# A change to a kernel

A Trainium2 kernel in raw Bass for eight cores. Each change is traced through the code before it is run; then its result is given, and at the end why.

## The inputs

From the reference program:

~~~python
kernel_name = 'mk_sandwich_d1_jaxref_1024_862c37'
def setup_inputs(seed: int = 0):
    np.random.seed(seed)
    _w = jnp.asarray
    def _L0_attn_setup():
        import jax, jax.numpy as jnp
        import numpy as np
        B, T = (4, 4096)
        D_MODEL, N_HEADS = (1024, 16)
        N_SINKS, WINDOW = (4, 512)
        D_HEAD = D_MODEL // N_HEADS
        key = jax.random.key(seed)
        k1, k2, k3, k4, k5 = jax.random.split(key, 5)
        s = D_MODEL ** (-0.5)
        x = jax.random.normal(k1, (B, T, D_MODEL), dtype=jnp.float32)
        Wq = jax.random.normal(k2, (D_MODEL, D_MODEL), dtype=jnp.float32) * s
        Wk = jax.random.normal(k3, (D_MODEL, D_MODEL), dtype=jnp.float32) * s
        Wv = jax.random.normal(k4, (D_MODEL, D_MODEL), dtype=jnp.float32) * s
        Wo = jax.random.normal(k5, (D_MODEL, D_MODEL), dtype=jnp.float32) * s
        return {'x': x, 'Wq': Wq, 'Wk': Wk, 'Wv': Wv, 'Wo': Wo}
    _L0_attn_in = _L0_attn_setup()
    def _L0_ffn_setup():
        import jax, jax.numpy as jnp
        import numpy as np
        def _bitlinear(x, w_latent):
            scale = jax.lax.stop_gradient(jnp.clip(jnp.mean(jnp.abs(w_latent), axis=1, keepdims=True), 1e-05, None))
            tern = jnp.clip(jnp.round(w_latent / scale), -1.0, 1.0)
            w = w_latent + jax.lax.stop_gradient(tern - w_latent)
            return x @ (w * scale).T
        key = jax.random.key(seed)
        ks = jax.random.split(key, 6)
        dim, hidden, rank = (1024, 4096, 16)
        B, S = (4, 4096)
        x = jax.random.normal(ks[0], (B, S, dim), dtype=jnp.float32)
        w_fc = 0.02 * jax.random.normal(ks[1], (hidden, dim), dtype=jnp.float32)
        w_proj = 0.02 * jax.random.normal(ks[2], (dim, hidden), dtype=jnp.float32)
        u = 0.02 * jax.random.normal(ks[3], (hidden, rank), dtype=jnp.float32)
        v = 0.02 * jax.random.normal(ks[4], (rank, dim), dtype=jnp.float32)
        fast_b = jax.random.normal(ks[5], (rank, rank), dtype=jnp.float32)
        gate = jnp.float32(0.05)
        return {'x': x, 'fast_b': fast_b, 'w_fc': w_fc, 'w_proj': w_proj, 'u': u, 'v': v, 'gate': gate}
    _L0_ffn_in = _L0_ffn_setup()
    _d = {
        "L0_attn_x": _L0_attn_in["x"],
        "L0_attn_Wq": _L0_attn_in["Wq"],
        "L0_attn_Wk": _L0_attn_in["Wk"],
        "L0_attn_Wv": _L0_attn_in["Wv"],
        "L0_attn_Wo": _L0_attn_in["Wo"],
        "L0_ffn_fast_b": _L0_ffn_in["fast_b"],
        "L0_ffn_w_fc": _L0_ffn_in["w_fc"],
        "L0_ffn_w_proj": _L0_ffn_in["w_proj"],
        "L0_ffn_u": _L0_ffn_in["u"],
        "L0_ffn_v": _L0_ffn_in["v"],
        "L0_ffn_gate": _L0_ffn_in["gate"],
    }
    _x0 = _d["L0_attn_x"]
    _d["L0_attn_x"] = jax.random.normal(jax.random.fold_in(jax.random.key(seed), 1), (2, 16384, 1024), dtype=_x0.dtype)
    del _x0
    return _d
~~~

## The kernel

This version passes the check below. Parts that the changes do not touch are left out, as marked.

~~~python
import numpy as np
from contextlib import ExitStack
import concourse.bass as bass
import concourse.mybir as mybir
from concourse.bass_utils import run_bass_kernel_spmd
F32 = mybir.dt.float32
BF16 = mybir.dt.bfloat16
FP8 = mybir.dt.float8e4
AF = mybir.ActivationFunctionType
ALU = mybir.AluOpType
AX = mybir.AxisListType
B, T, D = 2, 16384, 1024
HF, R = 4096, 16
NH, DH, SINKS, WIN, CTX = 16, 64, 4, 512, 516
CPB = 4
ACT_TOT = 516
ACT0 = T - ACT_TOT
NACT = ACT_TOT // CPB
NIN = ACT0 // CPB
TOK = NIN + NACT
EPS = 1e-5
NEG = -1.0e9
TT = 512
NTILE = TOK // TT
NSUB = TT // 128
NI = TOK // 128
ROWB = TOK - 256
DCN = D // 128
HCN = HF // 128
OCN = D // 128
NFU = HF // 128
NPU = OCN * 4
NUNIT = NFU + NPU
GRP = 4
NSLOT = 9
AHEAD = 7
NG = 6
GROWS = [128, 128, 128, 128, 128, 5]
CA, CB, CS, CN = 512, 640, 641, 645
T_QUAD = NG + 1
QSTEPS = 17
T_LAST = T_QUAD + 4 * QSTEPS
T_WO = T_LAST + 3
T_NORM = T_WO + 4
STEP_S = {3: 0, 8: 1, 11: 2, 14: 3}
STEP_T = {4: 0, 9: 1, 12: 2, 15: 3}
STEP_O = {7: 0, 10: 1, 13: 2, 16: 3}
def fc_step(j, hc):
    return 4 + 16 * (j - 1) + hc // 4
def proj_step(j, s, half):
    return s if j == 0 else 4 + 16 * (j - 1) + 8 + 2 * s + half
def build_nc():
    nc = bass.Bass("TRN2", target_bir_lowering=False)
    DI = lambda n, s: nc.dram_tensor(n, s, F32, kind="ExternalInput")
    t_x = DI("x", [TOK, D])
    t_ctx = DI("ctx", [CN, D])
    t_mw = DI("mw", [128, WIN])
    t_ms = DI("ms", [NH, SINKS])
    t_cvec = DI("cvec", [128, 8])
    t_id = DI("ident", [128, 128])
# ... lines 61 to 70 left out
    t_xa = nc.dram_tensor("xa", [NACT, D], F32, kind="Internal")
    t_out = nc.dram_tensor("out", [TOK, D], F32, kind="ExternalOutput")
    with ExitStack() as octx:
        sbuf = lambda n, s, dt: octx.enter_context(nc.sbuf_tensor(n, s, dt))
        s_fc = sbuf("Sfc", [128, DCN * HF], BF16)
        s_pj = sbuf("Spj", [128, HCN * D], FP8)
        hsc2 = sbuf("hsc2", [128, NFU], F32)
        oscb = sbuf("oscb", [128, D], F32)
        cvec = sbuf("cvecs", [128, 8], F32)
        identb = sbuf("identb", [128, 128], BF16)
# ... lines 81 to 99 left out
        with ExitStack() as pctx:
            psb = lambda n, s, dt: pctx.enter_context(nc.sbuf_tensor(n, s, dt))
# ... lines 102 to 112 left out
        with ExitStack() as actx:
            asb = lambda n, s, dt: actx.enter_context(nc.sbuf_tensor(n, s, dt))
            ctxT = asb("ctxT", [128, DCN * CN + 2], BF16)
            wsl = [asb(f"wsl{i}", [128, DCN * 256], BF16) for i in range(2)]
            QA = asb("QA", [128, 256], BF16)
            QB = asb("QB", [128, DCN * NH], BF16)
            KS = asb("KS", [128, DCN * SINKS], BF16)
            VS = asb("VS", [SINKS, D], BF16)
            mask = asb("mask", [128, WIN], BF16)
            msB = asb("msB", [NH, SINKS], F32)
            OT = asb("OT", [128, DCN * NACT + 2], BF16)
            ast6 = asb("ast6", [128, 12], F32)
            amv = asb("amv", [128, 16], F32)
            alv = asb("alv", [128, 8], F32)
            ars = asb("ars", [128, 8], F32)
            nmx = asb("nmx", [128, 4], F32)
            sB = asb("sB", [NH, 2 * SINKS], F32)
            pB = asb("pB", [NH, SINKS], BF16)
            pBT = asb("pBT", [SINKS, NH], BF16)
            with ExitStack() as lctx:
                lsb = lambda n, s, dt: lctx.enter_context(
                    nc.sbuf_tensor(n, s, dt))
                lrow = lsb("lrow", [128, D], F32)
                lnb = lsb("lnb", [128, D], BF16)
            with ExitStack() as kctx:
                ksb = lambda n, s, dt: kctx.enter_context(
                    nc.sbuf_tensor(n, s, dt))
                KT = ksb("KT", [128, 2 * WIN], BF16)
                Vt = ksb("Vt", [128, 4 * 256], BF16)
                Pb = ksb("Pb", [128, CTX], BF16)
                PT = ksb("PT", [128, 640], BF16)
            with ExitStack() as yctx:
                yB = yctx.enter_context(nc.sbuf_tensor("yB", [1, D], F32))
        fcb = [octx.enter_context(nc.psum_tensor(f"fcb{i}", [128, 512], F32))
               for i in range(3)]
        pjp = octx.enter_context(nc.psum_tensor("pjp", [128, 1024], F32))
        xp = octx.enter_context(nc.psum_tensor("xp", [128, 1024], F32))
        pt = octx.enter_context(nc.psum_tensor("pt", [128, 1024], BF16))
        pjb = [pjp[:, 0:512], pjp[:, 512:1024]]
        xh = [xp[:, 0:512], xp[:, 512:1024]]
        held = [xh[0], xh[1], fcb[0][:], fcb[1][:]]
        tbank = [b.bitcast(BF16) for b in pjb]
        xb = [b.bitcast(BF16) for b in xh]
        v3 = lambda t, w: t[:].rearrange("p (c t) -> p c t", t=w)
        sfc3 = v3(s_fc, HF)
# ... lines 158 to 170 left out
        def spj_cols(n):
            q, k = divmod(n - NFU, 4)
            return s_pj[:].rearrange("p (c o) -> p c o", o=D)[
                :, 8 * k:8 * k + 8, q * 128:q * 128 + 128]
        sem = lambda n: octx.enter_context(nc.semaphore(n))
# ... lines 176 to 179 left out
        d_idf = sem("d_idf")
        d_x0 = [sem("d_x00"), sem("d_x01")]
        d_stg = [sem(f"d_stg{i}") for i in range(NSLOT)]
        d_tr = [sem(f"d_tr{i}") for i in range(3)]
        d_xs = [sem("d_xs0"), sem("d_xs1")]
        d_xt = [sem("d_xt0"), sem("d_xt1")]
        d_xr = [sem("d_xr0"), sem("d_xr1")]
        d_out = [sem("d_out0"), sem("d_out1")]
        d_row = sem("d_row")
        d_msk = sem("d_msk")
        d_wt = [sem("d_wt0"), sem("d_wt1")]
        d_act = sem("d_act")
        d_xaw = sem("d_xaw")
        a_fbg = sem("a_fbg")
        p_g = sem("p_g")
        a_g = sem("a_g")
        a_abs = sem("a_abs")
        v_thr = sem("v_thr")
        v_us = sem("v_us")
        p_ut = sem("p_ut")
        a_ut = sem("a_ut")
        v_ab = sem("v_ab")
        p_lr = sem("p_lr")
        v_lr = sem("v_lr")
        p_un = sem("p_un")
# ... lines 205 to 211 left out
        v_lnr = sem("v_lnr")
        p_lt = sem("p_lt")
        a_lt = sem("a_lt")
        p_k = sem("p_k")
        a_k = sem("a_k")
        p_q = sem("p_q")
        a_q = sem("a_q")
        p_v = sem("p_v")
        a_v = sem("a_v")
        p_s = sem("p_s")
        v_mx = sem("v_mx")
        a_e = sem("a_e")
        v_pn = sem("v_pn")
        p_t = sem("p_t")
        a_t = sem("a_t")
        p_o = sem("p_o")
        a_o = sem("a_o")
        p_bt = sem("p_bt")
        a_bt = sem("a_bt")
        p_bo = sem("p_bo")
        a_bo = sem("a_bo")
        p_wo = sem("p_wo")
        a_wo = sem("a_wo")
        v_att = sem("v_att")
        p_fc = sem("p_fc")
        a_rl = sem("a_rl")
        v_r2 = sem("v_r2")
# ... lines 239 to 250 left out
        v_own = sem("v_own")
        a_own = sem("a_own")
        block = octx.enter_context(nc.Block())
        @block.sync
        def _(sync):
            def wload(n):
                m = n - NSLOT
                if m >= 0:
                    sync.wait_ge(v_ab, m + 1)
                    if m < NFU:
                        sync.dma_start_transpose(
                            sfc3[:, :, m * 128:m * 128 + 128], tern[m % 3][:]
                        ).then_inc(d_tr[m % 3], 16)
                if n < NFU:
                    src = t_wfc[n * 128:(n + 1) * 128, :]
                else:
                    q, k = divmod(n - NFU, 4)
                    src = t_wpj[q * 128:(q + 1) * 128, k * D:(k + 1) * D]
                sync.dma_start(stg[n % NSLOT][:], src).then_inc(
                    d_stg[n % NSLOT], 16)
            def load(dst, i, landed):
                if i >= NI - 2:
                    sync.wait_ge(d_xaw, 32)
                if i == NI - 1:
                    sync.dma_start(dst[:], t_xa[0:128, :]).then_inc(landed,
                                                                    16)
                    return
                sync.dma_start(dst[:], t_x[i * 128:(i + 1) * 128, :]
                               ).then_inc(landed, 16)
                if i == NI - 2:
                    sync.wait_ge(landed, 16 * (i // 2 + (landed is not
                                                         d_xs[0])))
                    sync.dma_start(dst[0:1, :], t_xa[128:129, :]
                                   ).then_inc(landed, 16)
            def after_norm1(i):
                if i >= NI:
                    return
                sync.wait_ge(v_xn, i + 1)
                if i % NSUB == 0:
                    sync.wait_ge(p_fc, HCN * (i // NSUB))
                s = i % NSUB
                sync.dma_start_transpose(
                    xnT3[:, :, s * 128:s * 128 + 128], xn[i % 2][:]
                ).then_inc(d_xt[i % 2], 16)
                if i + 2 < NI:
                    load(xs[i % 2], i + 2, d_xs[i % 2])
            def after_norm2(i):
                sync.wait_ge(v_out, i + 1)
                sync.dma_start(t_out[i * 128:(i + 1) * 128, :], yy[i % 2][:]
                               ).then_inc(d_out[i % 2], 16)
                if i + 2 < NI:
                    load(xr[i % 2], i + 2, d_xr[i % 2])
            load(xs[0], 0, d_xs[0])
            wload(0)
            load(xs[1], 1, d_xs[1])
            wload(1)
            wload(2)
            sync.dma_start(x0[0], t_x[256:384, :]).then_inc(d_x0[0], 16)
            wload(3)
            sync.dma_start(us[:], t_u[:, :]).then_inc(d_us, 16)
            sync.dma_start(x0[1], t_x[384:512, :]).then_inc(d_x0[1], 16)
            for n in range(4, 7):
                wload(n)
            sync.dma_start(identf[:], t_id[:, :]).then_inc(d_idf, 16)
            sync.wait_ge(v_xn, 1)
            wload(7)
            sync.wait_ge(v_xn, 2)
            for n in range(8, NUNIT):
                wload(n)
            sync.wait_ge(v_ab, NUNIT - 2)
            load(xs[0], 4, d_xs[0])
            sync.wait_ge(v_ab, NUNIT - 1)
            load(xs[1], 5, d_xs[1])
            sync.wait_ge(v_ab, NUNIT)
            load(xr[0], 0, d_xr[0])
            load(xr[1], 1, d_xr[1])
            for j in range(NTILE):
                i = NSUB * j
                if j > 0:
                    after_norm2(i - 1)
                after_norm1(i + 4)
                after_norm2(i)
                after_norm1(i + 5)
                after_norm2(i + 1)
                after_norm1(i + 6)
                after_norm1(i + 7)
                after_norm2(i + 2)
            after_norm2(NI - 1)
            sync.wait_ge(d_out[0], 16 * (NI // 2))
            sync.wait_ge(d_out[1], 16 * (NI // 2))
        @block.gpsimd
        def _(gp):
            def rows(g):
                if g > 0:
                    gp.wait_ge(v_lnr, g)
                gp.dma_start(lrow[0:GROWS[g], :],
                             t_ctx[g * 128:g * 128 + GROWS[g], :]
                             ).then_inc(d_row, 16)
            def weights(m, src):
                gp.dma_start(wsl[m % 2][:], src).then_inc(d_wt[m % 2], 16)
            piece = lambda t, q: t[q * 128:(q + 1) * 128, :]
            gp.dma_start(identb[:], t_id[:, :]).then_inc(d_cst, 16)
            gp.wait_ge(p_un, NPU)
            rows(0)
# ... lines 355 to 359 left out
            weights(1, piece(t_wq, 0))
            for g in range(3, NG):
                rows(g)
            for q in range(4):
                gp.wait_ge(p_k, 2 * q + 2)
                weights(3 * q + 2, piece(t_wv, q))
                gp.wait_ge(p_q, q + 1)
                weights(3 * q + 3, piece(t_wk, q + 1) if q < 3 else
                        piece(t_wo, 0))
                gp.wait_ge(p_v, 2 * q + 2)
                weights(3 * q + 4, piece(t_wq, q + 1) if q < 3 else
                        piece(t_wo, 1))
            gp.dma_start(xA, t_ctx[CA:CA + 128, :]).then_inc(d_act, 16)
# ... lines 373 to 383 left out
        def _(te):
            def turn(i):
                te.wait_ge(v_xn, i + 1)
                if i > 0:
                    te.wait_ge(a_xt, i)
                if i == 2:
                    te.wait_ge(a_ut, 1)
                for dc in range(DCN):
                    tr = te.transpose(pt[:, dc * 128:dc * 128 + 128],
                                      xn[i % 2][:, dc * 128:dc * 128 + 128],
                                      identb[:])
                tr.then_inc(p_xt, 1)
            def fc(j, hc):
# ... lines 397 to 399 left out
                elif n > 2:
                    te.wait_ge(v_r2, n - 2 - HCN)
                if j == 0:
                    te.wait_ge(d_tr[hc % 3], 16 * (hc // 3 + 1))
# ... lines 404 to 412 left out
            def proj_part(i, half, lo, hi, dst):
                j, s = divmod(i, NSUB)
                for hc in range(lo, hi):
                    if s == 0 and half == 0 and j == 0:
                        te.wait_ge(a_r2, hc + 1)
                    elif s == 0 and half == 0:
                        te.wait_ge(v_r2, HCN * (j - 1) + hc + 1)
                    mm = te.matmul(
                        dst,
# ... lines 422 to 426 left out
            def proj(i, half):
                n = 2 * i + half
                if i < NSUB:
                    if i > 1:
                        te.wait_ge(v_y, n - 3)
                    proj_part(i, 1, 0, HCN, pjb[i % 2]).then_inc(p_pj, 2)
                    return
                te.wait_ge(v_y, n - 1)
                proj_part(i, half, 0, HCN, pjb[half]).then_inc(p_pj, 1)
            def ut(g):
                te.wait_ge(v_us, g + 1)
                te.wait_ge(a_xt, NSUB if g > 0 else 2)
                if g > 0:
                    te.wait_ge(a_ut, g)
                for k in range(GRP):
                    c = ((g % 2) * GRP + k) * R
                    tr = te.transpose(pt[0:16, k * 128:k * 128 + 128],
                                      usd[:, c:c + R], identb[:])
                tr.then_inc(p_ut, 1)
            def low_rank(n):
                g, k = divmod(n, GRP)
                c = ((g % 2) * GRP + k) * 128
                te.wait_ge(a_ut, g + 1)
                for half in range(2):
                    if n > 0:
                        te.wait_ge(v_lr, 2 * (n - 1) + half + 1)
                    te.matmul(xh[half], uTs[0:16, c:c + 128],
                              gfold[0:16, half * 512:half * 512 + 512],
                              start=True, stop=True).then_inc(p_lr, 1)
            def unit(n):
                if n > NFU + 1:
                    te.wait_ge(a_ev, n - NFU - 1)
                te.wait_ge(v_ab, n + 1)
                for blk in range(DCN):
                    cols = slice(blk * 128, blk * 128 + 128)
                    mm = te.transpose(tbank[n % 2][:, cols],
                                      tern[n % 3][:, cols], identb[:])
                mm.then_inc(p_un, 1)
            def out_scale(q):
                if q == 0:
                    te.wait_ge(d_idf, 16)
                    te.wait_ge(a_rl, HCN)
                if q == 4:
                    te.wait_ge(a_osc, 1)
                te.wait_ge(v_thr, NFU // GRP + q + 1)
                te.matmul(fcb[2][:, (q % 4) * 128:(q % 4) * 128 + 128],
                          thr[:, NFU + q:NFU + q + 1].broadcast_to((128, 128)),
                          identf[:], start=True, stop=True).then_inc(p_osc, 1)
            def wt(m):
                te.wait_ge(d_wt[m % 2], 16 * (m // 2 + 1))
                return wsl[m % 2]
            def ln_turn(g):
# ... lines 479 to 482 left out
                elif g == 1:
                    te.wait_ge(v_y, 3)
                else:
                    te.wait_ge(a_lt, g - 1)
                for dc in range(DCN):
                    tr = te.transpose(xb[g % 2][:, dc * 128:dc * 128 + n],
                                      lnb[0:n, dc * 128:dc * 128 + 128],
                                      identb[0:n, 0:n])
                tr.then_inc(p_lt, 1)
            def keys(q, k):
                w = wt(3 * q)
                if k == 0:
                    if q == 0:
                        te.wait_ge(a_lt, NG)
                    else:
                        te.wait_ge(a_t, 4 * q)
                elif q > 0:
                    te.wait_ge(a_o, 2 * q)
                for dc in range(DCN):
                    mm = te.matmul(
                        xh[k], w[:, dc * 256 + k * 128:
                                 dc * 256 + k * 128 + 128],
                        ctxT3[:, dc, 0:WIN],
                        start=(dc == 0), stop=(dc == DCN - 1))
                if k == 1:
                    te.wait_ge(a_k, 2 * q + 1)
                    for kk in range(2):
                        for dc in range(DCN):
# ... lines 511 to 520 left out
                for lo, n, at in ((CA, 128, 0), (CB, 1, 256)):
                    for kk in range(2):
                        for dc in range(DCN):
                            mm = te.matmul(
                                xh[0][:, at + kk * n:at + kk * n + n],
                                w[:, dc * 256 + kk * 128:
                                  dc * 256 + kk * 128 + 128],
                                ctxT3[:, dc, lo:lo + n],
                                start=(dc == 0), stop=(dc == DCN - 1))
                mm.then_inc(p_q, 1)
            def values(q, k):
                w = wt(3 * q + 2)
                if k == 1:
                    te.wait_ge(a_t, 4 * q + 1)
                for kk in range(2):
                    lo = (2 * k + kk) * 128
                    for dc in range(DCN):
                        mm = te.matmul(
                            xh[1 - k][:, kk * 256:kk * 256 + 256],
                            ctxT3[:, dc, lo:lo + 128],
                            w[:, dc * 256:dc * 256 + 256],
                            start=(dc == 0), stop=(dc == DCN - 1))
                if k == 1:
                    te.wait_ge(a_v, 2 * q + 1)
                    for dc in range(DCN):
                        mm = te.matmul(
                            xh[1][0:SINKS, 0:256], ctxT3[:, dc, CS:CN],
                            w[:, dc * 256:dc * 256 + 256],
                            start=(dc == 0), stop=(dc == DCN - 1))
                mm.then_inc(p_v, 1)
            def scores(h):
                q, k = divmod(h, 4)
                r = slice(64 * (h % 2), 64 * (h % 2) + 64)
                te.wait_ge(a_q, q + 1)
                if h == 0:
                    te.wait_ge(d_msk, 32)
                if k > 0:
                    te.wait_ge(a_t, h)
                if k == 1:
                    te.wait_ge(a_v, 2 * q + 2)
                if k == 2:
                    te.wait_ge(a_o, 2 * q + 1)
                qa = QA[r, (k // 2) * 128:(k // 2) * 128 + 128]
                te.matmul(xh[0], identb[:], mask[:], start=True, stop=False)
                te.matmul(xh[0], qa, KT[r, (k // 2) * WIN:
                                        (k // 2) * WIN + WIN],
                          start=False, stop=True)
                te.matmul(xh[1][:, 0:SINKS], qa,
                          KS[r, (h // 2) * 4:(h // 2) * 4 + 4],
                          start=True, stop=True).then_inc(p_s, 1)
            def turn_p(h):
                te.wait_ge(v_pn, h + 1)
                for kc in range(4):
                    te.transpose(xb[0][:, kc * 128:kc * 128 + 128],
                                 Pb[:, kc * 128:kc * 128 + 128], identb[:])
                te.transpose(xb[0][0:SINKS, 512:640], Pb[:, WIN:CTX],
                             identb[:]).then_inc(p_t, 1)
            def weighted(h):
                q, k = divmod(h, 4)
                r = slice(64 * (h % 2), 64 * (h % 2) + 64)
                te.wait_ge(a_t, h + 1)
                if k == 0:
                    te.wait_ge(a_v, 2 * q + 2)
                for kc in range(4):
                    te.matmul(xh[1][r, 128:256],
                              Vt[:, kc * 256 + k * 64:kc * 256 + k * 64 + 64],
                              PT[:, kc * 128:kc * 128 + 128],
                              start=(kc == 0), stop=False)
                te.matmul(xh[1][r, 128:256], VS[:, h * 64:h * 64 + 64],
                          PT[0:SINKS, 512:640],
                          start=False, stop=True).then_inc(p_o, 1)
            def row_scores():
                te.wait_ge(a_t, NH)
                for c in range(DCN):
                    mm = te.matmul(xh[0][0:NH, 0:SINKS],
                                   QB[:, c * NH:c * NH + NH],
                                   KS[:, c * 4:c * 4 + 4],
                                   start=(c == 0), stop=(c == DCN - 1))
                mm.then_inc(p_s, 1)
            def row_turn():
                te.wait_ge(v_pn, NH + 1)
                te.transpose(xb[0][0:SINKS, 0:NH], pB[:],
                             identb[0:NH, 0:NH]).then_inc(p_bt, 1)
            def row_weighted():
                te.wait_ge(a_bt, 1)
                te.wait_ge(a_o, 8)
                for c in range(DCN):
                    mm = te.matmul(xh[1][:, c * NH:c * NH + NH],
                                   VS[:, c * 128:c * 128 + 128], pBT[:],
                                   start=True, stop=True)
                mm.then_inc(p_bo, 1)
# ... lines 612 to 627 left out
            def attend(t):
                if 1 <= t <= NG:
                    ln_turn(t - 1)
                elif T_QUAD <= t < T_LAST:
                    q, s = divmod(t - T_QUAD, QSTEPS)
                    if s < 2:
                        keys(q, s)
                    elif s == 2:
                        queries(q)
                    elif s in (5, 6):
                        values(q, s - 5)
                    elif s in STEP_S:
                        scores(4 * q + STEP_S[s])
                    elif s in STEP_T:
                        turn_p(4 * q + STEP_T[s])
                    else:
                        weighted(4 * q + STEP_O[s])
                elif t == T_LAST:
                    row_scores()
                elif t == T_LAST + 1:
                    row_turn()
                elif t == T_LAST + 2:
                    row_weighted()
                elif T_WO <= t < T_WO + 4:
                    outputs(t - T_WO)
            te.wait_ge(d_cst, 16)
            te.wait_ge(a_fbg, 1)
            te.wait_ge(d_w, 48)
# ... lines 656 to 667 left out
            low_rank(1)
            te.wait_ge(a_xt, NSUB)
            for n in range(NUNIT):
                if n >= NFU:
                    unit(n)
                if n % GRP == 1 and n + 3 < NFU:
                    ut(n // GRP + 1)
                if 2 <= n < HCN + 2:
                    fc(0, n - 2)
                if n == 0:
# ... lines 678 to 707 left out
        def _(sc):
            own = [0]
            def settled(inst):
                own[0] += 1
                inst.then_inc(a_own, 1)
                sc.wait_ge(a_own, own[0])
            def rstd(dst, tmp, var):
                n = var.shape[0]
                settled(sc.activation(tmp, var, AF.Ln, bias=eps_p[0:n, :]))
                return sc.activation(dst, tmp, AF.Exp, scale=-0.5)
            def rstd1(i):
                sc.wait_ge(v_x1, i + 1)
                rstd(rs1[:, i:i + 1], lv1[:, i:i + 1],
                     mv1[:, 2 * i + 1:2 * i + 2]).then_inc(a_x1, 1)
            def rstd2(i):
                sc.wait_ge(v_y2, i + 1)
                rstd(rs2[:, i:i + 1], lv2[:, i:i + 1],
                     mv2[:, 2 * i + 1:2 * i + 2]).then_inc(a_y2, 1)
            def turned(i):
                s = i % NSUB
                sc.wait_ge(p_xt, i + 1)
                sc.activation(xnT3[:, :, s * 128:s * 128 + 128],
                              pt[:].rearrange("p (c t) -> p c t", t=128),
                              AF.Copy).then_inc(a_xt, 1)
            def relu(j, hc):
                n = HCN * j + hc
                if 1 < n < HCN + 2:
                    sc.wait_ge(a_r2, n - 1)
                elif n > 1:
                    sc.wait_ge(v_r2, n - 1 - HCN)
                sc.wait_ge(p_fc, n + 1)
                sc.activation(rpp[n % 2][:], fcb[n % 3][:, 0:TT], AF.Relu,
                              scale=(hsc2 if j > 0 else thr)[:, hc:hc + 1]
                              ).then_inc(a_rl, 1)
            def square(hc):
                sc.wait_ge(a_rl, hc + 1)
                sc.activation(r2[:, hc * TT:(hc + 1) * TT], rpp[hc % 2][:],
                              AF.Square).then_inc(a_r2, 1)
            def abssum(n):
                sc.wait_ge(d_stg[n % NSLOT], 16 * (n // NSLOT + 1))
                if n > 0:
                    sc.wait_ge(a_abs, n)
                sc.activation(absd[:], stg[n % NSLOT][:], AF.Abs,
                              accum_out=wsum[:, n:n + 1]).then_inc(a_abs, 1)
            def evac(n):
                sc.wait_ge(p_un, n - NFU + 1)
                sc.activation(spj_cols(n),
                              tbank[n % 2].rearrange("p (c t) -> p c t",
                                                     t=128),
                              AF.Copy, saturate=False).then_inc(a_ev, 1)
            def out_scale(half):
                sc.wait_ge(p_osc, 4 * half + 4)
                sc.activation(oscb[:, half * 512:half * 512 + 512],
                              fcb[2][:, 0:512], AF.Copy,
                              scale=8.0).then_inc(a_osc, 1)
            def ut_copy(g):
                if g > 1:
                    sc.wait_ge(p_lr, 2 * GRP * (g - 1))
                sc.wait_ge(p_ut, g + 1)
                sc.activation(uTs[0:16, (g % 2) * 512:(g % 2) * 512 + 512],
                              pt[0:16, 0:512], AF.Copy).then_inc(a_ut, 1)
            def norm_rstd(g, n):
                sc.wait_ge(v_lst, g + 1)
                rstd(ars[0:n, g:g + 1], alv[0:n, g:g + 1],
                     amv[0:n, 2 * g + 1:2 * g + 2]).then_inc(a_lrs, 1)
            def ln_turned(g):
                n = GROWS[g]
                sc.wait_ge(p_lt, g + 1)
                sc.activation(
                    ctxT3[:, :, g * 128:g * 128 + n],
                    xb[g % 2].rearrange("p (c t) -> p c t", t=128)[:, :, 0:n],
                    AF.Copy).then_inc(a_lt, 1)
            def keys(q, k):
                sc.wait_ge(p_k, 2 * q + k + 1)
                cp = sc.activation(KT[:, k * WIN:k * WIN + WIN], xh[k],
                                   AF.Copy)
                if k == 1:
                    cp = sc.activation(KS[:, q * 8:q * 8 + 8], xh[0][:, 0:8],
                                       AF.Copy)
                cp.then_inc(a_k, 1)
            def queries(q):
                sc.wait_ge(p_q, q + 1)
                if q == 0:
                    sc.wait_ge(v_zero, 1)
                sc.activation(QA[:], xh[0][:, 0:256], AF.Copy)
                for e in range(2):
                    r = slice(64 * e, 64 * e + 64)
                    at = 36 * q + e
                    cp = sc.activation(QB[r, at:at + 19:18],
                                       xh[0][r, 256:258], AF.Copy)
                cp.then_inc(a_q, 1)
            def values(q, k):
                sc.wait_ge(p_v, 2 * q + k + 1)
                cp = sc.activation(Vt[:, k * 512:k * 512 + 512], xh[1 - k],
                                   AF.Copy)
                if k == 1:
                    cp = sc.activation(VS[:, q * 256:q * 256 + 256],
                                       xh[1][0:SINKS, 0:256], AF.Copy)
                cp.then_inc(a_v, 1)
            def scores(h):
                sc.wait_ge(v_mx, h + 1)
                sc.activation(Pb[:], xp[:, 0:CTX], AF.Exp, scale=0.125,
                              bias=nmx[:, 1:2],
                              accum_out=nmx[:, 2:3]).then_inc(a_e, 1)
            def turn_p(h):
                sc.wait_ge(p_t, h + 1)
                sc.activation(PT[:, 0:512], xb[0][:, 0:512], AF.Copy)
                sc.activation(PT[0:SINKS, 512:640], xb[0][0:SINKS, 512:640],
                              AF.Copy).then_inc(a_t, 1)
            def weighted(h):
                if h % 2 == 1:
                    sc.wait_ge(p_o, h + 1)
                    sc.activation(OT3[:, h // 2, 0:128], xh[1][:, 128:256],
                                  AF.Copy).then_inc(a_o, 1)
            def row_scores():
                sc.wait_ge(v_mx, NH + 1)
                sc.activation(sB[:, 4:8], sB[:, 0:4], AF.Exp, scale=0.125,
                              bias=nmx[0:NH, 1:2],
                              accum_out=nmx[0:NH, 2:3]).then_inc(a_e, 1)
            def row_turn():
                sc.wait_ge(p_bt, 1)
                sc.activation(pBT[:], xb[0][0:SINKS, 0:NH],
                              AF.Copy).then_inc(a_bt, 1)
            def row_weighted():
                sc.wait_ge(p_bo, 1)
                for e in range(2):
                    r = slice(64 * e, 64 * e + 64)
                    cp = sc.activation(
                        OT3[r, :, 128:129],
                        xh[1][r, e:e + 127:18].unsqueeze(2), AF.Copy)
                cp.then_inc(a_bo, 1)
            def outputs(p):
                if p % 2 == 1:
                    cols = slice((p // 2) * 512, (p // 2) * 512 + 512)
                    sc.wait_ge(p_wo, p + 1)
                    sc.activation(yA[:, cols], xh[0], AF.Copy)
                    sc.activation(yB[:, cols], xh[1][0:1, :],
                                  AF.Copy).then_inc(a_wo, 1)
            def attend(t):
                if t <= NG:
                    if t < NG:
                        norm_rstd(t, GROWS[t])
                    if t > 0:
                        ln_turned(t - 1)
                elif t < T_LAST:
                    q, s = divmod(t - T_QUAD, QSTEPS)
                    if s < 2:
                        keys(q, s)
                    elif s == 2:
                        queries(q)
                    elif s in (5, 6):
                        values(q, s - 5)
                    elif s in STEP_S:
                        scores(4 * q + STEP_S[s])
                    elif s in STEP_T:
                        turn_p(4 * q + STEP_T[s])
                    else:
                        weighted(4 * q + STEP_O[s])
                elif t == T_LAST:
                    row_scores()
                elif t == T_LAST + 1:
                    row_turn()
                elif t == T_LAST + 2:
                    row_weighted()
                elif t < T_WO + 4:
                    outputs(t - T_WO)
                elif t == T_NORM:
                    norm_rstd(NG, 128)
                elif t == T_NORM + 1:
                    norm_rstd(NG + 1, 1)
            sc.dma_start(cvec[:], t_cvec[:, :]).then_inc(d_cv, 16)
            sc.dma_start(fbTf[:], t_fbT[:, :]).then_inc(d_w, 16)
# ... lines 880 to 885 left out
            sc.wait_ge(d_w, 48)
            sc.activation(fbTg[:], fbTf[:], AF.Copy,
                          scale=gatef[0:16, 0:1]).then_inc(a_fbg, 1)
            rstd1(1)
            abssum(1)
# ... lines 891 to 896 left out
            sc.activation(gfold[:], pjp[0:16, :], AF.Copy,
                          scale=0.5).then_inc(a_g, 1)
            ut_copy(0)
            turned(2)
# ... lines 901 to 940 left out
        def _(ve):
            own = [0]
            def settled(inst):
                own[0] += 1
                inst.then_inc(v_own, 1)
                ve.wait_ge(v_own, own[0])
            def rows1(i):
                return x0[i - 2] if i in (2, 3) else xs[i % 2][:]
            def stats1(i):
                if i in (2, 3):
                    ve.wait_ge(d_x0[i - 2], 16)
                else:
                    ve.wait_ge(d_xs[i % 2], 16 * (i // 2 + (i < 2))
                               + (16 if i == NI - 2 else 0))
                if i > 0:
                    ve.wait_ge(v_x1, i)
                ve.bn_stats(st6[:, 0:6], rows1(i)[:, 0:512])
                settled(ve.bn_stats(st6[:, 6:12], rows1(i)[:, 512:1024]))
                ve.bn_aggr(mv1[:, 2 * i:2 * i + 2], st6[:]).then_inc(v_x1, 1)
            def apply1(i):
                ve.wait_ge(a_x1, i + 1)
                if 1 < i < 6:
                    ve.wait_ge(p_xt, i - 1)
                elif i > 1:
                    ve.wait_ge(d_xt[i % 2], 16 * (i // 2 - 2))
                ve.tensor_scalar(xn[i % 2][:], rows1(i),
                                 mv1[:, 2 * i:2 * i + 1], rs1[:, i:i + 1],
                                 ALU.subtract, ALU.mult).then_inc(v_xn, 1)
            def norm1(i):
                stats1(i)
                apply1(i)
            def scaled(i, half):
# ... lines 973 to 982 left out
                ve.tensor_tensor(yy[i % 2][:, cols], src, oscb[:, cols],
                                 ALU.mult).then_inc(v_y, 1)
                ve.wait_ge(v_y, n + 1)
                if half == 0 and i > 0:
# ... lines 987 to 989 left out
            def stats2(i):
                ve.wait_ge(v_st, 2 * i + 2)
                ve.bn_aggr(mv2[:, 2 * i:2 * i + 2], s2[:]).then_inc(v_y2, 1)
            def norm2(i):
                ve.wait_ge(a_y2, i + 1)
                settled(ve.tensor_scalar(yy[i % 2][:], yy[i % 2][:],
                                         mv2[:, 2 * i:2 * i + 1],
                                         rs2[:, i:i + 1],
                                         ALU.subtract, ALU.mult))
            def plus_x(i):
                ve.wait_ge(d_xr[i % 2], 16 * (i // 2 + 1)
                           + (16 if i == NI - 2 else 0))
                ve.tensor_tensor(yy[i % 2][:], yy[i % 2][:], xr[i % 2][:],
                                 ALU.add).then_inc(v_out, 1)
            def square(j, hc):
                n = HCN * j + hc
                ve.wait_ge(a_rl, n + 1)
                ve.tensor_tensor(r2[:, hc * TT:(hc + 1) * TT],
                                 fcb[n % 3][:, 0:TT], rpp[n % 2][:],
                                 ALU.mult).then_inc(v_r2, 1)
            def group(g):
                ve.wait_ge(a_abs, GRP * g + GRP)
                c = slice(GRP * g, GRP * g + GRP)
                if g < NFU // GRP:
# ... lines 1014 to 1017 left out
                    ve.tensor_tensor(hsc2[:, c], thr[:, c], thr[:, c],
                                     ALU.mult).then_inc(v_thr, 1)
                    settled(ve.reciprocal(rthr[:, c], thr[:, c]))
                    if g > 1:
                        ve.wait_ge(p_ut, g - 1)
                    ve.tensor_tensor(
# ... lines 1024 to 1026 left out
                        rthr[:, c].unsqueeze(2).broadcast_to((128, GRP, R)),
                        ALU.mult).then_inc(v_us, 1)
                else:
                    q = NFU + g - NFU // GRP
# ... lines 1031 to 1035 left out
                    ve.tensor_scalar(nthr[:, q:q + 1], thr[:, q:q + 1], -1.0,
                                     None, ALU.mult).then_inc(v_thr, 1)
                ve.wait_ge(v_thr, g + 1)
            def cut(n):
# ... lines 1040 to 1058 left out
                else:
                    settled(ve.tensor_scalar(below[n % 2][:],
                                             stg[n % NSLOT][:],
                                             nthr[:, c:c + 1], None,
                                             ALU.is_lt))
                ve.scalar_tensor_tensor(tern[n % 3][:], stg[n % NSLOT][:],
# ... lines 1065 to 1067 left out
            def stats(g, src):
                n = src.shape[0]
                ve.bn_stats(ast6[0:n, 0:6], src[:, 0:512])
                settled(ve.bn_stats(ast6[0:n, 6:12], src[:, 512:1024]))
                ve.bn_aggr(amv[0:n, 2 * g:2 * g + 2],
                           ast6[0:n, :]).then_inc(v_lst, 1)
                ve.wait_ge(a_lrs, g + 1)
            def ln(g):
                n = GROWS[g]
                if g == 0:
                    ve.memset(QB[:], 0.0).then_inc(v_zero, 1)
                ve.wait_ge(d_row, 16 * (g + 1))
                stats(g, lrow[0:n, :])
                if g > 0:
                    ve.wait_ge(p_lt, g)
                ve.tensor_scalar(lnb[0:n, :], lrow[0:n, :],
                                 amv[0:n, 2 * g:2 * g + 1],
                                 ars[0:n, g:g + 1], ALU.subtract,
                                 ALU.mult).then_inc(v_lnr, 1)
            def scores(h):
                ve.wait_ge(p_s, h + 1)
                settled(ve.reduce_max(nmx[:, 0:1], xp[:, 0:CTX], axis=AX.X,
                                      negate=True))
                ve.tensor_scalar(nmx[:, 1:2], nmx[:, 0:1], 0.125, None,
                                 ALU.mult).then_inc(v_mx, 1)
                ve.wait_ge(a_e, h + 1)
                settled(ve.reciprocal(nmx[:, 3:4], nmx[:, 2:3]))
                ve.tensor_scalar(Pb[:], Pb[:], nmx[:, 3:4], None,
                                 ALU.mult).then_inc(v_pn, 1)
            def row_scores():
                ve.wait_ge(p_s, NH + 1)
                ve.wait_ge(d_msk, 32)
                settled(ve.tensor_tensor(sB[:, 0:4], xh[0][0:NH, 0:SINKS],
                                         msB[:], ALU.add))
                settled(ve.reduce_max(nmx[0:NH, 0:1], sB[:, 0:4], axis=AX.X,
                                      negate=True))
                ve.tensor_scalar(nmx[0:NH, 1:2], nmx[0:NH, 0:1], 0.125, None,
                                 ALU.mult).then_inc(v_mx, 1)
                ve.wait_ge(a_e, NH + 1)
                settled(ve.reciprocal(nmx[0:NH, 3:4], nmx[0:NH, 2:3]))
                ve.tensor_scalar(pB[:], sB[:, 4:8], nmx[0:NH, 3:4], None,
                                 ALU.mult).then_inc(v_pn, 1)
            def residual(k, y, x):
                n = y.shape[0]
                g = NG + k
                ve.wait_ge(a_wo, 2)
                stats(g, y)
                settled(ve.tensor_scalar(y, y, amv[0:n, 2 * g:2 * g + 1],
                                         ars[0:n, g:g + 1], ALU.subtract,
                                         ALU.mult))
                ve.wait_ge(d_act, 16 * (k + 1))
                ve.tensor_tensor(y, y, x, ALU.add).then_inc(v_att, 1)
            def attend(t):
                if t < NG:
                    ln(t)
                elif T_QUAD <= t < T_LAST:
                    q, s = divmod(t - T_QUAD, QSTEPS)
                    if s in STEP_S:
                        scores(4 * q + STEP_S[s])
                elif t == T_LAST:
                    row_scores()
                elif t == T_NORM:
                    residual(0, yA, xA)
                elif t == T_NORM + 1:
                    residual(1, yB[:], xB)
# ... lines 1133 to 1188 left out
def _stage_inputs(L0_attn_x, Wq, Wk, Wv, Wo, fast_b, w_fc, w_proj, u, v, gate):
    x = np.ascontiguousarray(np.asarray(L0_attn_x, dtype=np.float32))
    def _stw(W):
        W = np.asarray(W, np.float32)
        return np.ascontiguousarray(
            W.reshape(DCN, 128, 4, 256).transpose(2, 1, 0, 3).reshape(
                512, DCN * 256))
    shared = {
# ... lines 1197 to 1207 left out
        "cvec": np.tile(np.array([[1.0, 0.5, -0.5, EPS, 2.0, -1.0, 0, 0]],
# ... lines 1209 to 1212 left out
    for core in range(8):
# ... lines 1214 to 1239 left out
    for core in range(8):
# ... lines 1241 to 1249 left out
~~~

## The check

Each version is built for the chip and then run in the instruction-level simulator with its race detector on. The run must end, and the outputs must be finite and agree with the reference within bounds. A version can fail by a data race, a semaphore race, a deadlock, NaN or inf, wrong values, a read of memory that it has not written, or a refusal by the build. The simulator fills memory that was never written with NaN and refuses most reads of bytes that still belong to an earlier tile. The race detector takes semaphore waits and drains, with what follows from them, as order. Queue order serves between TensorE's matmuls and transposes, except in the row-tile case below; on another engine it does not order a compute instruction's write after an earlier compute instruction's read, whatever the distance. It also counts as data races, when nothing orders them, two engines on one PSUM bank and 32-partition quadrant, reads included; two matmuls from different row tiles of one tiling mode into one bank and quadrant; and two Pool instructions in which different Q7 cores both read or both write the same 16 partitions, the cores being counted from each operand's start partition. A wait on an engine's compute instruction covers its earlier compute instructions. Most reads of SBUF or PSUM bytes last written under another tensor's name are refused, padding included.

## Change 1, to the kernel above

~~~diff
--- before.py
+++ after.py
@@ -43,7 +43,6 @@
 T_WO = T_LAST + 3
 T_NORM = T_WO + 4
 STEP_S = {3: 0, 8: 1, 11: 2, 14: 3}
-STEP_T = {4: 0, 9: 1, 12: 2, 15: 3}
 STEP_O = {7: 0, 10: 1, 13: 2, 16: 3}
 def fc_step(j, hc):
     return 4 + 16 * (j - 1) + hc // 4
@@ -139,7 +138,7 @@
                     nc.sbuf_tensor(n, s, dt))
                 KT = ksb("KT", [128, 2 * WIN], BF16)
                 Vt = ksb("Vt", [128, 4 * 256], BF16)
-                Pb = ksb("Pb", [128, CTX], BF16)
+                Pb = ksb("Pb", [128, 640], BF16)
                 PT = ksb("PT", [128, 640], BF16)
             with ExitStack() as yctx:
                 yB = yctx.enter_context(nc.sbuf_tensor("yB", [1, D], F32))
@@ -189,6 +188,8 @@
         d_msk = sem("d_msk")
         d_wt = [sem("d_wt0"), sem("d_wt1")]
         d_act = sem("d_act")
+        d_pt = sem("d_pt")
+        v_pad = sem("v_pad")
         d_xaw = sem("d_xaw")
         a_fbg = sem("a_fbg")
         p_g = sem("p_g")
@@ -222,8 +223,6 @@
         v_mx = sem("v_mx")
         a_e = sem("a_e")
         v_pn = sem("v_pn")
-        p_t = sem("p_t")
-        a_t = sem("a_t")
         p_o = sem("p_o")
         a_o = sem("a_o")
         p_bt = sem("p_bt")
@@ -300,6 +299,18 @@
                                ).then_inc(d_out[i % 2], 16)
                 if i + 2 < NI:
                     load(xr[i % 2], i + 2, d_xr[i % 2])
+            def attend(t):
+                q, s = divmod(t - T_QUAD, QSTEPS)
+                if 0 <= q < 4 and s in STEP_S:
+                    h = 4 * q + STEP_S[s]
+                    sync.wait_ge(v_pn, h + 1)
+                    if h > 0:
+                        sync.wait_ge(p_o, h)
+                    else:
+                        sync.wait_ge(v_pad, 1)
+                    sync.dma_start_transpose(
+                        PT[:].rearrange("p (c t) -> p c t", t=128), Pb[:]
+                    ).then_inc(d_pt, 16)
             load(xs[0], 0, d_xs[0])
             wload(0)
             load(xs[1], 1, d_xs[1])
@@ -327,14 +338,20 @@
             for j in range(NTILE):
                 i = NSUB * j
                 if j > 0:
+                    attend(fc_step(j, 3))
                     after_norm2(i - 1)
-                after_norm1(i + 4)
-                after_norm2(i)
-                after_norm1(i + 5)
-                after_norm2(i + 1)
-                after_norm1(i + 6)
-                after_norm1(i + 7)
-                after_norm2(i + 2)
+                    for hc in range(7, HCN, 4):
+                        attend(fc_step(j, hc))
+                for s in range(NSUB):
+                    if s < 3:
+                        after_norm1(i + 4 + s)
+                        if s == 2:
+                            after_norm1(i + 7)
+                    if j > 0:
+                        attend(proj_step(j, s, 0))
+                        attend(proj_step(j, s, 1))
+                    if s < 3:
+                        after_norm2(i + s)
             after_norm2(NI - 1)
             sync.wait_ge(d_out[0], 16 * (NI // 2))
             sync.wait_ge(d_out[1], 16 * (NI // 2))
@@ -495,7 +512,7 @@
                     if q == 0:
                         te.wait_ge(a_lt, NG)
                     else:
-                        te.wait_ge(a_t, 4 * q)
+                        te.wait_ge(a_e, 4 * q)
                 elif q > 0:
                     te.wait_ge(a_o, 2 * q)
                 for dc in range(DCN):
@@ -531,7 +548,7 @@
             def values(q, k):
                 w = wt(3 * q + 2)
                 if k == 1:
-                    te.wait_ge(a_t, 4 * q + 1)
+                    te.wait_ge(a_e, 4 * q + 1)
                 for kk in range(2):
                     lo = (2 * k + kk) * 128
                     for dc in range(DCN):
@@ -555,7 +572,7 @@
                 if h == 0:
                     te.wait_ge(d_msk, 32)
                 if k > 0:
-                    te.wait_ge(a_t, h)
+                    te.wait_ge(a_e, h)
                 if k == 1:
                     te.wait_ge(a_v, 2 * q + 2)
                 if k == 2:
@@ -568,17 +585,10 @@
                 te.matmul(xh[1][:, 0:SINKS], qa,
                           KS[r, (h // 2) * 4:(h // 2) * 4 + 4],
                           start=True, stop=True).then_inc(p_s, 1)
-            def turn_p(h):
-                te.wait_ge(v_pn, h + 1)
-                for kc in range(4):
-                    te.transpose(xb[0][:, kc * 128:kc * 128 + 128],
-                                 Pb[:, kc * 128:kc * 128 + 128], identb[:])
-                te.transpose(xb[0][0:SINKS, 512:640], Pb[:, WIN:CTX],
-                             identb[:]).then_inc(p_t, 1)
             def weighted(h):
                 q, k = divmod(h, 4)
                 r = slice(64 * (h % 2), 64 * (h % 2) + 64)
-                te.wait_ge(a_t, h + 1)
+                te.wait_ge(d_pt, 16 * (h + 1))
                 if k == 0:
                     te.wait_ge(a_v, 2 * q + 2)
                 for kc in range(4):
@@ -590,7 +600,7 @@
                           PT[0:SINKS, 512:640],
                           start=False, stop=True).then_inc(p_o, 1)
             def row_scores():
-                te.wait_ge(a_t, NH)
+                te.wait_ge(a_e, NH)
                 for c in range(DCN):
                     mm = te.matmul(xh[0][0:NH, 0:SINKS],
                                    QB[:, c * NH:c * NH + NH],
@@ -638,9 +648,7 @@
                         values(q, s - 5)
                     elif s in STEP_S:
                         scores(4 * q + STEP_S[s])
-                    elif s in STEP_T:
-                        turn_p(4 * q + STEP_T[s])
-                    else:
+                    elif s in STEP_O:
                         weighted(4 * q + STEP_O[s])
                 elif t == T_LAST:
                     row_scores()
@@ -806,14 +814,11 @@
                 cp.then_inc(a_v, 1)
             def scores(h):
                 sc.wait_ge(v_mx, h + 1)
-                sc.activation(Pb[:], xp[:, 0:CTX], AF.Exp, scale=0.125,
+                if h > 0:
+                    sc.wait_ge(d_pt, 16 * h)
+                sc.activation(Pb[:, 0:CTX], xp[:, 0:CTX], AF.Exp, scale=0.125,
                               bias=nmx[:, 1:2],
                               accum_out=nmx[:, 2:3]).then_inc(a_e, 1)
-            def turn_p(h):
-                sc.wait_ge(p_t, h + 1)
-                sc.activation(PT[:, 0:512], xb[0][:, 0:512], AF.Copy)
-                sc.activation(PT[0:SINKS, 512:640], xb[0][0:SINKS, 512:640],
-                              AF.Copy).then_inc(a_t, 1)
             def weighted(h):
                 if h % 2 == 1:
                     sc.wait_ge(p_o, h + 1)
@@ -859,9 +864,7 @@
                         values(q, s - 5)
                     elif s in STEP_S:
                         scores(4 * q + STEP_S[s])
-                    elif s in STEP_T:
-                        turn_p(4 * q + STEP_T[s])
-                    else:
+                    elif s in STEP_O:
                         weighted(4 * q + STEP_O[s])
                 elif t == T_LAST:
                     row_scores()
@@ -1090,10 +1093,13 @@
                                       negate=True))
                 ve.tensor_scalar(nmx[:, 1:2], nmx[:, 0:1], 0.125, None,
                                  ALU.mult).then_inc(v_mx, 1)
+                if h == 0:
+                    ve.wait_ge(p_lt, NG)
+                    ve.memset(Pb[:, CTX:640], 0.0).then_inc(v_pad, 1)
                 ve.wait_ge(a_e, h + 1)
                 settled(ve.reciprocal(nmx[:, 3:4], nmx[:, 2:3]))
-                ve.tensor_scalar(Pb[:], Pb[:], nmx[:, 3:4], None,
-                                 ALU.mult).then_inc(v_pn, 1)
+                ve.tensor_scalar(Pb[:, 0:CTX], Pb[:, 0:CTX], nmx[:, 3:4],
+                                 None, ALU.mult).then_inc(v_pn, 1)
             def row_scores():
                 ve.wait_ge(p_s, NH + 1)
                 ve.wait_ge(d_msk, 32)
~~~

### Trace

1. The diff, hunk by hunk.
 - `STEP_T` goes, leaving steps s=4, 9, 12 and 15 of each quad empty.
 - `Pb` grows from 516 to 640 columns (1032 to 1280 bytes).
 - New `d_pt`, `v_pad`; `p_t`, `a_t` removed.
 - sync gains `attend(t)`: a DMA transpose of `Pb` into `PT`, after `v_pn`, plus `p_o` (h>0) or `v_pad` (h=0).
 - The sync tile loop is interleaved with those attends.
 - TensorE: `keys`, `values` k=1, `scores` and `row_scores` wait on `a_e` in place of `a_t`; `turn_p` goes, and with it `te.wait_ge(v_pn, h + 1)`; `weighted` waits on `d_pt`.
 - ScalarE: `scores` waits `d_pt >= 16*h` and writes `Pb[:, 0:CTX]`; `turn_p` goes.
 - VectorE: a memset of `Pb[:, CTX:640]` at h=0 after `p_lt >= NG`; the rescale is limited to 0:CTX.

2. Transpose shape. The source is [128,640] bf16, the destination [128,5,128]. Chunk 4 gives `PT[p, 512+t] = Pb[t, 512+p]`, so p=0..3 hold the sinks, which is what `PT[0:SINKS, 512:640]` reads. The issuer is sync, so HWDGE; the dtype is 2 bytes and 128 partitions is a multiple of 16. The layout matches.

3. Is `PT` 32-byte aligned, as the Trainium skill's "DMA: Bandwidth & Descriptors" page requires of a transpose? Packed sizes in actx: 10324+8192+512+256+64+2048+1024+16+2068+48+64+32+32+16+32+8+32 = 24768 = 774*32. KT and Vt add 4096 before Pb, and Pb adds 1280 before PT, multiples of 32 too. Both are aligned if the region's base is. That base lies in unprinted lines; no fault shows here.

4. kctx is 2048+2048+1280+1280 = 6656 bytes, so actx ends near 31500. The preparation region holds only three of the nine `stg` slots, 12288 bytes, and with its other tensors about 31100 bytes, so the attention region sets the maximum, which moves up slightly.

5. Who writes the pad, and is `lnb` finished? `lnb` occupies bytes 4096..6144 of the shared region, the pad 5128..5376. The memset follows `ve.wait_ge(p_lt, NG)`, after all six `ln_turn` reads. For h=0 sync waits `v_pad`, so columns 516..639 are written under the name `Pb` before the first read. PT's bytes over `lnb` are written after `v_pn >= 1`, later still. Closed.

6. `Pb` and `PT` reuse. Exp for h waits `d_pt >= 16*h`: h=0 none, h=1 needs 16, h=15 needs 240. Transpose h waits `v_pn >= h+1`, which follows that Exp, so only one transpose is in flight and the count is unambiguous. PT overwrite: `p_o >= h` means `weighted(h-1)` has read it. All transposes here are on sync, one stream.

7. Can the sync order deadlock? Transpose h is queued at the step of scores(h); `weighted(h)` comes 4 or 2 steps later. Before step 12 sync needs `v_xn` for i+7, before step 1 `v_out` for i-1. VectorE's placing of `norm1` and `plus_x` is left out. A block needs VectorE to do these more than about two steps late; the old sync order (i+7 before `after_norm2(i+2)`) points the other way. NTILE=8 reaches t=115, past T_LAST=75, and negative q is guarded. No cycle appears in the printed lines.

8. Bank reuse with `a_e`. scores(h) for k>0 waits `a_e >= h`: the Exp over `xp[:, 0:516]` follows `v_mx`, so both readers of h-1 are finished. `keys(q,0)` waits `a_e >= 4q`, `keys(q,1)` waits `a_o >= 2q`. `values(q,1)` writes `xh[0]` after `a_e >= 4q+1`. `weighted(h)` waits `d_pt`, later than `v_pn`. These hold.

9. Which write lost a wait through the removal of `turn_p`? At s=3 scores(4q) writes `xh[0]` and `xh[1][:, 0:4]`. VectorE's `reduce_max` and ScalarE's Exp both read `xp[:, 0:CTX]`, columns 512..515 of which lie in the `xh[1]` bank. At s=4 the old TensorE queue stood at `te.wait_ge(v_pn, h + 1)`, past both reads. At s=5 `values(q, 0)` writes `xh[1 - k]` = `xh[1]`, columns 0..511. Its own waits are `wt(3q+2)` only; the `a_e` wait is under `if k == 1`. So nothing inside the attention code now orders `values(q,0)` after the reads of scores(4q).

10. Does the FFN work between s=3 and s=5 order it by accident? scores(4q) is at t=10, 27, 44, 61; minus 4, modulo 16: positions 6, 7, 8, 9. Values follow at 8, 9, 10, 11.
 - q=0: scores after about hc=27, values after proj(i,0), which waits for `v_r2` through hc=31. VectorE's attend at hc=27 presumably precedes that square, so this may be covered.
 - q=1: scores after hc=31, values after proj(i,1). The waits between are `v_r2` of hc=31 and `v_y >= 2i`. If VectorE attends after that square, neither covers its scores.
 - q=2: scores after proj(i,0), values after proj(i+1,0), which waits `v_y >= 2i+1`: only `scaled(i,0)`. If VectorE attends after `scaled(i,0)`, its scores are not covered.
 - q=3: scores after proj(i,1), values after proj(i+2,0)'s predecessor, proj(i+1,1), which waits `v_y >= 2i+2`: only `scaled(i,1)`. The same gap.

11. The VectorE and TensorE main loops are partly left out, so whether attend follows its square or scaled there is not printed. Sync's `attend(fc_step(j, 3))` mirrors an attend after hc=3, pointing to work first and attend second. `d_wt` does not help: the gpsimd load for 3q+2 waits on `p_k` only.

12. The consequence: a TensorE write to bank `xh[1]` can overlap VectorE or ScalarE reads on the same quadrants, and replaces the sink scores in columns 0..3. The skill's PSUM page treats that pair as a collision even at disjoint columns.

13. Weighing. Transpose, pad, `Pb`/`PT` reuse and counts hold; the sync order seems workable. The fault met first is the unordered `values(q,0)` write of `xh[1]` against the reads of scores(4q), expected at q=1 or later. The doubt is an accidental order through `v_y` or `v_r2` in the unprinted loops. Forecast: a data race in PSUM.

Verdict before the run: it fails with a data race (chance of passing: 19 in 100).

### Result

The version failed with a data race.

~~~text
PsumBankConflict: PSUM bank conflict (core 0): PE WRITE(xp) and the earlier DVE READ(xp) both use PSUM bank 6, partitions 0-31, and nothing orders them: the earlier instruction is DVE instruction #435 and engine PE is only synchronized with DVE instructions through #434.
Prior Instruction I-9178 : DVE TensorReduce out=[dt.float32@nmx_set:[[4, 128], [1, 1]]] in=[dt.float32@xp_set:[[1024, 128], [1, 516]]] op=AluOpType.max axis=AxisListType.X negate=True  update:S[v_own]++1
Current Instruction I-2989 :  PE Matmult out=[dt.float32@xp_set+512:[[1024, 128], [1, 256]]] in=[dt.bfloat16@wsl1_set:[[2048, 128], [1, 256]], dt.bfloat16@ctxT_set:[[5162, 128], [1, 128]]] start_tensor_calc=True stop_tensor_calc=False tile_size=(128, 128) tile_position=(0, 0) 
~~~

## Trying a fix

Step 9 found this fault. The PE write at `xp_set+512`, moving 256 columns of `wsl1` with `start_tensor_calc=True`, is `values(q, 0)` for q=1 or 3. DVE #435 is `reduce_max` of `scores(4q)`; PE is synchronized only through #434. Both k need `a_e >= 4 * q + 1`.

~~~diff
--- before.py
+++ after.py
@@ -548,6 +548,5 @@
             def values(q, k):
                 w = wt(3 * q + 2)
-                if k == 1:
-                    te.wait_ge(a_e, 4 * q + 1)
+                te.wait_ge(a_e, 4 * q + 1)
                 for kk in range(2):
                     lo = (2 * k + kk) * 128
~~~

`a_e` follows `v_mx`, so one wait puts `values(q, 0)` after both readers of `xp[:, 0:CTX]`. It is no stricter in queue position than the removed `v_pn` wait at s=4, so it adds no cycle. The other `xp` writes, the `nmx` reuse and the `d_pt` counts recount as ordered. What remains is a second fault the race hid: the interleaved sync order against the left-out VectorE loop, or the region of `PT`. Passing is more likely. Chance of passing: 75 in 100.

The patched version passed the check.

The run confirms that the unconditional `a_e` wait cures the fault and that the sync order and `PT`'s place pass the check; the patched version was not run on a chip. It gives up only the unsafe overlap of `values(q, 0)` with the two reads of `xp`. The DMA transpose of `Pb` stays whole.

## Why change 1 failed

The deciding rule is that two engines on one PSUM bank and quadrant need an order between them, reads included; the check states it, and so does the Trainium skill's PSUM page. Before the change, the `te.wait_ge(v_pn, h + 1)` of `turn_p` held TensorE behind both readers. On a chip an overlap raises `PSUM_COLLISION`, and an early matmul replaces the sink scores. How often the two overlap on a chip was not measured.

The trace in hindsight. The forecast was right, and by the real cause. Step 9 decided it. Step 10's positions recount correctly, as do its `v_y` waits of 2i, 2i+1 and 2i+2 for q=1, 2, 3. Step 11 and the "presumably" for q=0 rested on left-out VectorE and TensorE loops; the result settles that the gap is real for an odd q. The base alignment in step 3 and the sync order in step 7 were also left open; the patched version keeps the transpose and that order, so the checker accepts both. The base's alignment on a chip is not run.

To carry over. When a stage that sat between a PSUM read and the next write of that bank is removed, list every later writer of each bank the read spans, here four columns into a second bank, and name the wait that now orders each one.
